# A change to a kernel

A Trainium2 kernel in raw Bass. Each change is traced through the code before it is run; then its result is given, and at the end why.

## The inputs

From the reference program:

~~~python
kernel_name = 'mk_conv_preact_d2_conv_nhwc128_db3f7d'
~~~

The reference program's inputs, by name, type and shape:

~~~text
x: float32 [64, 56, 56, 128]
L0_conv_qkv_w: float32 [128, 384]
L0_conv_qkv_b: float32 [384]
L0_conv_proj_w: float32 [128, 128]
L0_conv_proj_b: float32 [128]
L1_conv_qkv_w: float32 [128, 384]
L1_conv_qkv_b: float32 [384]
L1_conv_proj_w: float32 [128, 128]
L1_conv_proj_b: float32 [128]
L1_conv_bias_table: float32 [169, 4]
~~~

## The kernel

This version passes the check below. Parts that the changes do not touch are left out, as marked.

~~~python
from contextlib import ExitStack
import concourse.bass as bass
from concourse import mybir
F32 = mybir.dt.float32
ACT = mybir.ActivationFunctionType
ALU = mybir.AluOpType
AX = mybir.AxisListType
IMAGES, SIDE, CH = 64, 56, 128
WS, SHIFT, HEADS, GROUPS = 7, 3, 4, 32
HD = CH // HEADS
N = WS * WS
WPAD = 64
WINS = SIDE // WS
PAIRS = WINS // 2
STRIPS = SIDE // WS
TOK = WINS * N
PITCH = SIDE + SHIFT
ROWS_STRIP = WS * PITCH
IMG = PITCH * PITCH
RING = 3
TOTAL = IMAGES * STRIPS
LAG = 2 * STRIPS
LEAD = 2 * STRIPS
JT = 4
PT = TOK // JT
VW = HD + 1
GN_EPS = 1e-5
TABLE_SIDE = 2 * WS - 1
SCALE = {"A": float(CH) ** -0.5, "B": float(HD) ** -0.5}
STEPS = 2 * TOTAL
ALONE = LAG
SCHEDULE = [(-2, 2, False), (2, ALONE - 2, True), (ALONE - 2, ALONE + 4, False),
            (ALONE + 4, STEPS - ALONE - 2, True), (STEPS - ALONE - 2, STEPS - ALONE + 2, False),
            (STEPS - ALONE + 2, STEPS - 2, True), (STEPS - 2, STEPS + 2, False)]
def place(win):
    pp, w, a = win // 4, win // 2 % 2, win % 2
    return 2 * pp + a, w
class Step:
    def __init__(self, n, stream, strip, parity, part):
        self.n, self.stream, self.strip = n, stream, strip
        self.parity = parity
        self.part = part
        self.g = strip if stream == "A" else strip + LAG
        self.leads = stream == "A" or part == 2
def step_at(u):
    if u < 0 or u >= STEPS:
        return None
    if u < ALONE:
        return Step(u, "A", u, u % 2, 0)
    if u >= STEPS - ALONE:
        return Step(u, "B", u - TOTAL, u % 2, 2)
    if u % 2 == 0:
        return Step(u, "A", LAG + (u - ALONE) // 2, 0, 1)
    return Step(u, "B", (u - ALONE) // 2, 1, 1)
def later(step, it):
    rate = 1 if step.part == 1 else 2
    return Step(step.n + it * 2, step.stream, step.strip + it * rate, step.parity, step.part)
def walk(eng, body):
    for lo, hi, looped in SCHEDULE:
        if looped:
            with eng.Fori(0, (hi - lo) // 2) as it:
                for u in (lo, lo + 1):
                    body(*[later(step_at(u + k), it) for k in (-2, -1, 0, 1, 2)])
        else:
            for u in range(lo, hi):
                body(*[step_at(u + k) for k in (-2, -1, 0, 1, 2)])
def at_least(eng, sem, value):
    if not isinstance(value, int) or value > 0:
        eng.wait_ge(sem, value)
def when(eng, value, wanted, body):
    if isinstance(value, int):
        if value == wanted:
            body()
    else:
        with eng.If(value == wanted):
            body()
def ring_at(eng, strip):
    r = strip % (RING * STRIPS)
    gap = IMG - STRIPS * ROWS_STRIP
    if isinstance(strip, int):
        return r * ROWS_STRIP + (r // STRIPS) * gap
    r = eng.snap(r)
    return eng.snap(r * ROWS_STRIP + (r >> 3) * gap).with_bounds(min_val=0, max_val=RING * IMG - gap - ROWS_STRIP)
def rows(ring, off, col, width=SIDE, n=WS):
    v = ring[:, bass.ds(off + col, (n - 1) * PITCH + width)]
    return bass.AP(v.tensor, v.offset, [v.ap[0], [PITCH, n], [1, width]])
X_MEAN, X_VAR = 0, 1
X1_CHAN, X1_MEAN, X1_VAR = 0, 3, 5
def at_time(eng, step, phase, body):
    if step is None or not step.leads:
        return
    if isinstance(step.g, int):
        if STRIPS <= step.g < TOTAL + STRIPS:
            when(eng, step.g % STRIPS, phase, body)
    elif step.part == 1:
        when(eng, step.g & (STRIPS - 1), phase, body)
    else:
        when(eng, step.g, phase + (STRIPS if step.part == 0 else TOTAL), body)
def window_attention_layers(nc, x, qkv_w, qkv_b, proj_w, proj_b, bias_rev, mask, ident_in, group_in, out):
    with ExitStack() as ctx:
        ctx.enter_context(nc.allow_non_contiguous_dma("small loads of biases and the relative bias table"))
        def sb(name, shape):
            return ctx.enter_context(nc.sbuf_tensor(name, shape, F32))
        def sem(name):
            return ctx.enter_context(nc.semaphore(name))
        score_banks = ctx.enter_context(nc.psum_tensor("score_banks", [128, HEADS, 512], F32))
        q_bank, k_bank, v_bank, ot_bank = [
            ctx.enter_context(nc.psum_tensor(f"{b}_bank", [128, 512], F32)) for b in ("q", "k", "v", "ot")]
        y_bank = k_bank
        o_banks = [v_bank, ot_bank]
        swap_bank = score_banks[:, 2, :]
        stat_col = swap_bank[:, 508:509]
        ident = sb("ident", [128, 128])
# ... lines 114 to 119 left out
        mask_tab = sb("mask_tab", [128, 2 * PAIRS * N])
        bias_tab = sb("bias_tab", [128, HEADS * N])
        minus_half = sb("minus_half", [128, 1])
        eps = sb("eps", [128, 1])
        idle_dve = sb("idle_dve", [128, 1])
        zero = sb("zero", [128, 1])
        xr = sb("xr", [128, RING * IMG])
        x1r = sb("x1r", [128, RING * IMG])
# ... lines 128 to 132 left out
        logits = sb("logits", [128, HEADS, PAIRS, N])
        neg_max = sb("neg_max", [128, HEADS, PAIRS])
        probs = sb("probs", [128, HEADS, PAIRS, WPAD])
        probs_t = sb("probs_t", [128, 2, 2, 2, 2, N])
        sums = sb("sums", [128, 2, HEADS * 2])
        inv_sums = sb("inv_sums", [128, 2, HEADS * 2])
        o_sb = sb("o_sb", [128, PAIRS, CH])
# ... lines 140 to 142 left out
        bn = {s: sb(f"bn_{s}", [128, STRIPS * 6]) for s in "AB"}
# ... lines 144 to 153 left out
        bias_in = sem("bias_in")
# ... lines 155 to 158 left out
        x_stored = sem("x_stored")
# ... lines 160 to 162 left out
        q_done, k_done, v_done = sem("q_done"), sem("k_done"), sem("v_done")
        q_copied, k_copied = sem("q_copied"), sem("k_copied")
        v_copied0, v_copied1 = sem("v_copied0"), sem("v_copied1")
        scores_done = sem("scores_done")
        biased = sem("biased")
        max_done = sem("max_done")
        shifted = sem("shifted")
        exp_done = sem("exp_done")
        pt_done, pt_copied = sem("pt_done"), sem("pt_copied")
        o_done = sem("o_done")
        sums_safe, sums_inverted = sem("sums_safe"), sem("sums_inverted")
        o_scaled = sem("o_scaled")
        ot_done, ot_copied = sem("ot_done"), sem("ot_copied")
        y_done, y_taken = sem("y_done"), sem("y_taken")
        x1_written = sem("x1_written")
        y_swapped, y_staged, y_stored = sem("y_swapped"), sem("y_staged"), sem("y_stored")
# ... lines 179 to 187 left out
        def stat_matmul(pe, s, image):
            at_least(pe, chan_done[s], image + 1)
            nc.tensor.matmul(stat_col, group_avg[:, :], chan[s][:, 0:1], start=True, stop=True)\
                .then_inc(gmean_mm[s], 1)
        def spread_matmul(pe, s, image):
            at_least(pe, spread_out[s], image + 1)
            nc.tensor.matmul(stat_col, group_avg[:, :], spread[s][:, :], start=True, stop=True)\
                .then_inc(gvar_mm[s], 1)
        def mean_copy(act, s, image):
            at_least(act, gmean_mm[s], image + 1)
            nc.scalar.copy(gmean[s][:, :], stat_col).then_inc(gmean_out[s], 1)
        def var_copy(act, s, image):
            at_least(act, gvar_mm[s], image + 1)
            nc.scalar.activation(gvar[s][:, :], stat_col, ACT.Identity, bias=eps[:, :]).then_inc(gvar_out[s], 1)
        def image_before(t):
            return (t >> 3) - 1
        def v_half(step, a):
            src = v_bank[a * WPAD:(a + 1) * WPAD, :].rearrange("p (g h d) -> p g h d", g=4, h=HEADS)
            dst = v_bd[step.parity][a * WPAD:(a + 1) * WPAD].rearrange("p b w h a v -> p (b w) h a v")
            return dst[:, :, :, a, 0:HD], src
        def slot_of(c, parity=0):
            return c % 2 if isinstance(c, int) else parity
        block = ctx.enter_context(nc.Block())
        @block.sync
        def _(sp):
            def chunk(images, k):
                at = k * (TOK * CH)
                return bass.AP(images.tensor, at if isinstance(k, int) else sp.snap(at),
                               [[JT * CH, PT], [1, JT * CH]])
            def load(c, k, slot, swapped):
                src = chunk(x, k)
                if not isinstance(swapped, int):
                    swapped = sp.snap(swapped)
                at_least(sp, x_swapped, swapped)
                sp.dma_start(x_in[slot][:, :], src).then_inc(x_loaded[slot], 16)
            for slot in range(2):
                load(slot, slot, slot, 0)
# ... lines 225 to 232 left out
            def relative_bias(q):
                first = (WS - 1 - q // WS) * TABLE_SIDE + WS - 1 - q % WS
                src = bass.AP(bias_rev.tensor, bias_rev.offset + first,
                              [[TABLE_SIDE ** 2, 1], [TABLE_SIDE ** 2, HEADS], [TABLE_SIDE, WS], [1, WS]])
                dst = bias_tab[q:q + 1, :].rearrange("p (h a b) -> p h a b", h=HEADS, a=WS)
                sp.dma_start(dst, src).then_inc(bias_in, 16)
# ... lines 239 to 246 left out
            def step(before, prev, cur, nxt, after):
                if cur is not None and cur.stream == "A":
                    c = cur.strip + LEAD + 1
                    if isinstance(c, int):
                        if c < TOTAL + LEAD:
                            paired = c < LAG + LEAD
                            load(c, c % TOTAL, c % 2 if paired else 0, c - 1 if paired else c)
                    elif cur.part == 0:
                        load(c, c, 1 - cur.parity, c - 1)
                    else:
                        load(c, c % TOTAL, 0, c)
                if before is not None and before.stream == "B":
                    m = before.strip
                    at_least(sp, y_staged, m + 1)
                    sp.dma_start(chunk(out, m), out_st[:, :]).then_inc(y_stored, 16)
# ... lines 262 to 268 left out
            def pad_image(ring, img, done, to_low):
                off = img % RING * IMG
                own = SHIFT if to_low else 0
                for r0, c0, n, width, dr, dc in ((own, 0, SIDE, SHIFT, 0, 1), (0, own, SHIFT, SIDE, 1, 0),
                                                 (0, 0, SHIFT, SHIFT, 1, 1)):
                    first = rows(ring, off + r0 * PITCH, c0, width, n)
                    second = rows(ring, off + (r0 + dr * SIDE) * PITCH, c0 + dc * SIDE, width, n)
                    dst, src = (first, second) if to_low else (second, first)
                    nc.gpsimd.tensor_copy(dst, src).then_inc(done, 1)
# ... lines 278 to 291 left out
            def publish(s, normed):
                for to, of in ((cur_mean[s], gmean[s]), (cur_rstd[s], grstd[s])):
                    at_least(pool, norm_done, normed)
                    nc.gpsimd.tensor_tensor(to[:, :], of[:, :], zero[:, :], ALU.add).then_inc(stats_cur[s], 1)
# ... lines 296 to 301 left out
            def image(i, before, a_normed, b_normed):
                finish_stats("A", i + 1, before)
                if b_normed is not None:
                    pool.wait_ge(x1_written, i * STRIPS)
                    pad_image(x1r, i - 1, x1_padded, True)
                    finish_stats("B", i - 1, before + 3)
                publish("A", a_normed)
                if b_normed is not None:
                    publish("B", b_normed)
                pool.wait_ge(x_stored, (i + 3) * STRIPS)
                pad_image(xr, i + 2, x_padded, False)
# ... lines 313 to 321 left out
        def _(act):
# ... lines 323 to 325 left out
            def store_chunk(c, with_stats, step=None):
                def after_swap(copy, s, image):
                    at_least(act, x_swapped, c + 1)
                    copy(act, s, image)
                if step is not None:
                    at_time(act, step, X1_MEAN, lambda: after_swap(mean_copy, "B", image_before(step.g)))
                    at_time(act, step, X1_VAR, lambda: after_swap(var_copy, "B", image_before(step.g)))
                if with_stats:
                    when(act, c & 7, X_MEAN, lambda: after_swap(mean_copy, "A", image_before(c)))
                    when(act, c & 7, X_VAR, lambda: after_swap(var_copy, "A", image_before(c)))
                dst = rows(xr, ring_at(act, c), 0)
                dst = bass.AP(dst.tensor, dst.offset, [dst.ap[0], [PITCH, WS], [JT, SIDE // JT], [1, JT]])
                src = swap_bank[:, 0:TOK].rearrange("p (j r q) -> p r q j", j=JT, r=WS)
                at_least(act, x_swapped, c + 1)
                nc.scalar.copy(dst, src).then_inc(x_stored, 1)
            with act.Fori(0, STRIPS) as c:
                store_chunk(c, False)
            with act.Fori(STRIPS, LEAD) as c:
                store_chunk(c, True)
            def step(before, prev, cur, nxt, after):
                if nxt is not None:
                    s = nxt.stream
                    at_least(act, q_done, nxt.n + 1)
                    nc.scalar.activation(q_t[:, :], q_bank[:, 0:TOK], ACT.Identity,
                                         bias=b_q_scaled[s][:, :], scale=SCALE[s]).then_inc(q_copied, 1)
                    at_least(act, k_done, nxt.n + 1)
                    nc.scalar.activation(k_t[:, :], k_bank[:, 0:TOK], ACT.Identity,
                                         bias=b_qkv[s][:, 1:2]).then_inc(k_copied, 1)
                if cur is not None:
                    for hp in range(2):
                        at_least(act, pt_done, cur.n * 2 + hp + 1)
                        src = score_banks[:, hp, :].rearrange("p (b q) -> p b q", q=WPAD)[:, :, 0:N]
                        dst = probs_t[:, hp].rearrange("p a b w q -> p (a b w) q")
                        nc.scalar.copy(dst, src).then_inc(pt_copied, 1)
                if cur is not None and cur.stream == "A":
                    store_chunk(cur.strip + LEAD, True, cur)
                else:
                    at_time(act, cur, X1_MEAN, lambda: mean_copy(act, "B", image_before(cur.g)))
                    at_time(act, cur, X1_VAR, lambda: var_copy(act, "B", image_before(cur.g)))
                if before is not None and before.stream == "B":
                    m = before.strip
                    at_least(act, y_stored, m * 16)
                    at_least(act, y_swapped, m + 1)
                    nc.scalar.copy(out_st[:, :], score_banks[0:PT, 2, :]).then_inc(y_staged, 1)
                if nxt is not None:
                    at_least(act, v_done, nxt.n + 1)
                    nc.scalar.copy(*v_half(nxt, 0)).then_inc(v_copied0, 1)
                if prev is not None:
                    at_least(act, ot_done, prev.n + 1)
                    src = ot_bank[:, :].rearrange("p (w q) -> p w q", q=WPAD)[:, :, 0:N]\
                        .rearrange("p w (i j) -> p w i j", j=WS)
                    dst = o_t[:, :].rearrange("p (i w j) -> p w i j", w=WINS, j=WS)
                    nc.scalar.activation(dst, src, ACT.Identity, bias=b_qkv[prev.stream][:, 2:3])\
                        .then_inc(ot_copied, 1)
                if nxt is not None:
                    for hp in range(2):
                        at_least(act, shifted, nxt.n * 2 + hp + 1)
                        heads = slice(2 * hp, 2 * hp + 2)
                        nc.scalar.activation(
                            probs[:, heads].rearrange("p h j k -> p (h j) k")[:, :, 0:N],
                            logits[:, heads].rearrange("p h j k -> p (h j) k"), ACT.Exp).then_inc(exp_done, 1)
            walk(act, step)
        @block.vector
        def _(dve):
            for buf in (bias_tab, probs, xn[0], xn[1], v_bd[0]):
                shape = " ".join("abcdefg"[:len(buf.shape) - 1])
                nc.vector.memset(buf[:].rearrange(f"p {shape} -> p ({shape})"), 0.0)
            nc.vector.memset(v_bd[1][:].rearrange("p a b c d e -> p (a b c d e)"), 0.0).then_inc(buffers_set, 1)
            dve.wait_ge(buffers_set, 1)
            nc.vector.memset(eps[:, :], GN_EPS)
            for i in range(2):
                for a in range(2):
                    ones = v_bd[i][a * WPAD:(a + 1) * WPAD].rearrange("p b w h a v -> p (b w h) a v")
                    nc.vector.memset(ones[:, :, a, HD:VW], 1.0)
            dve.wait_ge(consts_in, 16 * 11)
            nc.vector.tensor_scalar(b_q_scaled["A"][:, :], b_qkv["A"][:, 0:1], SCALE["A"], None, ALU.mult)
            nc.vector.tensor_scalar(b_q_scaled["B"][:, :], b_qkv["B"][:, 0:1], SCALE["B"], None, ALU.mult)\
                .then_inc(buffers_set, 1)
            for b in (q_bank, k_bank, v_bank, ot_bank):
                nc.vector.memset(b[:, :], 0.0)
            nc.vector.memset(score_banks[:, :, :].rearrange("p h c -> p (h c)"), 0.0).then_inc(banks_set, 1)
            def chunk_stats(c):
                at_least(dve, x_stored, c + 1)
                nc.vector.bn_stats(bn["A"][:, bass.ds((c & 7) * 6, 6)], rows(xr, ring_at(dve, c), 0))\
                    .then_inc(bn_done["A"], 1)
            def channel_stats(s, count):
                at_least(dve, bn_done[s], count)
                nc.vector.memset(idle_dve[:, :], 0.0)
                nc.vector.bn_aggr(chan[s][:, :], bn[s][:, :]).then_inc(chan_done[s], 1)
            for first in (0, STRIPS):
                with dve.Fori(first, first + STRIPS) as c:
                    chunk_stats(c)
                if first == 0:
                    channel_stats("A", STRIPS)
            dve.wait_ge(stats_cur["A"], 2)
            channel_stats("A", 2 * STRIPS)
            def normalise(st):
                s, strip = st.stream, st.strip
                at_least(dve, v_done, st.n - 1)
                img = strip >> 3
                at_least(dve, stats_cur[s], img * 2 + 2)
                at_least(dve, x_padded if s == "A" else x1_padded, img * 3 + 3)
                off = ring_at(dve, strip)
                start = SHIFT * PITCH + SHIFT if s == "A" else 0
                v = rows(xr if s == "A" else x1r, off + start, 0)
                src = bass.AP(v.tensor, v.offset, [v.ap[0], [WS, WINS], [PITCH, WS], [1, WS]])
                dst = xn[st.parity][:, :].rearrange("p (w q) -> p w q", q=WPAD)[:, :, 0:N]\
                    .rearrange("p w (i j) -> p w i j", j=WS)
                nc.vector.tensor_scalar(dst, src, cur_mean[s][:, :], cur_rstd[s][:, :],
                                        ALU.subtract, ALU.mult).then_inc(norm_done, 1)
            def scores_to_logits(st):
                for hp in range(2):
                    heads = slice(2 * hp, 2 * hp + 2)
                    n = st.n * 2 + hp + 1
                    if st.stream == "A":
                        last = (st.strip & 7) + 1 >> 3
                        table = mask_tab[:, bass.ds(last * (PAIRS * N), PAIRS * N)]
                        table = bass.AP(table.tensor, table.offset, [table.ap[0], [0, 2], [1, PAIRS * N]])
                        src = score_banks[:, heads, 0:PAIRS * N]
                        dst = logits[:, heads].rearrange("p h j k -> p h (j k)")
                    else:
                        if hp == 0:
                            at_least(dve, bias_in, (N + 1) * 16)
                        table = bias_tab[:, 2 * hp * N:(2 * hp + 2) * N]
                        table = bass.AP(table.tensor, table.offset, [table.ap[0], [N, 2], [0, PAIRS], [1, N]])
                        src = score_banks[:, heads, 0:PAIRS * N].rearrange("p h (j k) -> p h j k", k=N)
                        dst = logits[:, heads]
                    at_least(dve, scores_done, n)
                    nc.vector.tensor_tensor(dst, src, table, ALU.add).then_inc(biased, 1)
                    at_least(dve, biased, n)
                    rows_of = logits[:, heads].rearrange("p h j k -> p (h j) k")
                    top = neg_max[:, heads].rearrange("p h j -> p (h j)")
                    nc.vector.tensor_reduce(top, rows_of, AX.X, ALU.max, negate=True).then_inc(max_done, 1)
                    at_least(dve, max_done, n)
                    nc.vector.tensor_tensor(
                        rows_of, rows_of,
                        bass.AP(top.tensor, top.offset, [top.ap[0], [1, 2 * PAIRS], [0, N]]),
                        ALU.add).then_inc(shifted, 1)
            def add_residual(st):
                s = st.stream
                off = ring_at(dve, st.strip)
                at_least(dve, y_done, st.n + 1)
                y = y_bank[:, 0:TOK].rearrange("p (i c) -> p i c", i=WS)
                if s == "A":
                    place = off + SHIFT * PITCH
                    nc.vector.scalar_tensor_tensor(
                        rows(x1r, place, SHIFT), y, b_proj[s][:, :], rows(xr, place, SHIFT),
                        ALU.add, ALU.add).then_inc(y_taken, 1)
                    at_least(dve, y_taken, st.n + 1)
                    nc.vector.bn_stats(bn[s_x1][:, bass.ds((st.strip & 7) * 6, 6)],
                                       rows(x1r, place, SHIFT)).then_inc(x1_written, 1)
                else:
                    nc.vector.scalar_tensor_tensor(
                        y_t[:, :].rearrange("p (i c) -> p i c", i=WS), y, b_proj[s][:, :],
                        rows(x1r, off, 0), ALU.add, ALU.add).then_inc(y_taken, 1)
            s_x1 = "B"
            def scale_outputs(st):
                for pp in range(2):
                    n = st.n * 2 + pp + 1
                    o = o_banks[pp][:, 0:HEADS * 2 * VW].rearrange("p (g v) -> p g v", v=VW)
                    at_least(dve, o_done, n)
                    nc.vector.tensor_scalar(sums[:, pp, :], o[:, :, HD], 0.5, None, ALU.max)\
                        .then_inc(sums_safe, 1)
                    at_least(dve, sums_safe, n)
                    nc.vector.reciprocal(inv_sums[:, pp, :], sums[:, pp, :]).then_inc(sums_inverted, 1)
                    at_least(dve, sums_inverted, n)
                    inv = inv_sums[:, pp, :]
                    inv = bass.AP(inv.tensor, inv.offset, [inv.ap[0], [2, HEADS], [1, 2], [0, HD]])
                    nc.vector.tensor_tensor(
                        o_sb[:, 2 * pp:2 * pp + 2, :].rearrange("p a (h d) -> p h a d", h=HEADS),
                        o[:, :, 0:HD].rearrange("p (h a) d -> p h a d", h=HEADS), inv, ALU.mult)\
                        .then_inc(o_scaled, 1)
            def step(before, prev, cur, nxt, after):
                if nxt is not None:
                    at_least(dve, v_done, nxt.n + 1)
                    nc.vector.tensor_copy(*v_half(nxt, 1)).then_inc(v_copied1, 1)
                chunk = cur.strip + LEAD if cur is not None and cur.stream == "A" else None
                if chunk is not None:
                    chunk_stats(chunk)
                if after is not None:
                    normalise(after)
                if chunk is not None:
                    when(dve, chunk & 7, STRIPS - 1, lambda: channel_stats("A", chunk + 1))
                if nxt is not None:
                    scores_to_logits(nxt)
                if prev is not None:
                    add_residual(prev)
                at_time(dve, cur, X1_CHAN, lambda: channel_stats_x1(cur))
                if cur is not None:
                    scale_outputs(cur)
            def channel_stats_x1(cur):
                at_least(dve, x1_written, (cur.g >> 3) * STRIPS)
                nc.vector.memset(idle_dve[:, :], 0.0)
                nc.vector.bn_aggr(chan["B"][:, :], bn["B"][:, :]).then_inc(chan_done["B"], 1)
            walk(dve, step)
        @block.tensor
        def _(pe):
# ... lines 523 to 525 left out
            def swap_chunk(c, slot, loaded, with_stats):
                if with_stats:
                    when(pe, c & 7, X_MEAN, lambda: stat_matmul(pe, "A", image_before(c)))
                    when(pe, c & 7, X_VAR, lambda: spread_matmul(pe, "A", image_before(c)))
                at_least(pe, x_loaded[slot], loaded)
                for j in range(JT):
                    last = nc.tensor.transpose(swap_bank[:, j * PT:(j + 1) * PT],
                                               x_in[slot][:, j * CH:(j + 1) * CH], ident[0:PT, 0:PT])
                last.then_inc(x_swapped, 1)
            def first_chunks(half_c):
                for slot in range(2):
                    c = half_c * 2 + slot
                    at_least(pe, x_stored, c)
                    swap_chunk(c, slot, half_c * 16 + 16, not isinstance(c, int))
            first_chunks(0)
            with pe.Fori(1, LEAD // 2) as half_c:
                first_chunks(half_c)
            pe.wait_ge(x_stored, LEAD)
            def step(before, prev, cur, nxt, after):
                if nxt is not None:
# ... lines 546 to 552 left out
                    nc.tensor.matmul(k_bank[:, 0:TOK], w[:, CH:2 * CH], moving, start=True, stop=True)\
                        .then_inc(k_done, 1)
                if cur is not None:
                    for hp in range(2):
                        at_least(pe, exp_done, cur.n * 2 + hp + 1)
                        for h2 in range(2):
                            for pp in range(2):
                                b = h2 * 2 + pp
                                last = nc.tensor.transpose(
                                    score_banks[:, hp, b * 128:(b + 1) * 128],
                                    probs[:, 2 * hp + h2, 2 * pp:2 * pp + 2, :].rearrange("p j k -> p (j k)"),
                                    ident[:, :])
                        last.then_inc(pt_done, 1)
                if cur is not None:
                    image = image_before(cur.g)
                    def mean_b():
                        stat_matmul(pe, "B", image)
                        if cur.stream == "B":
                            at_least(pe, gmean_out["B"], image + 1)
                    def var_b():
                        spread_matmul(pe, "B", image)
                        if cur.stream == "B":
                            at_least(pe, gvar_out["B"], image + 1)
# ... lines 576 to 586 left out
                if before is not None and before.stream == "B":
                    at_least(pe, y_taken, before.n + 1)
                    for j in range(JT):
                        last = nc.tensor.transpose(score_banks[0:PT, 2, j * CH:(j + 1) * CH],
                                                   y_t[:, j::JT], ident[:, :])
                    last.then_inc(y_swapped, 1)
                if nxt is not None:
                    at_least(pe, o_scaled, (nxt.n - 2) * 2 + 1)
                    for b in range(WINS // 2):
                        last = nc.tensor.matmul(v_bank[:, b * CH:(b + 1) * CH],
                                                tokens[:, b * 2 * WPAD:(b + 1) * 2 * WPAD],
                                                w[:, 2 * CH:3 * CH], start=True, stop=True)
                    last.then_inc(v_done, 1)
                if prev is not None:
                    at_least(pe, o_scaled, prev.n * 2 + 2)
                    for j in range(PAIRS):
                        first = (4 * (j // 2) + j % 2) * WPAD
                        dst = ot_bank[:, first:first + 3 * WPAD]
                        dst = bass.AP(dst.tensor, dst.offset, [dst.ap[0], [2 * WPAD, 2], [1, WPAD]])
                        last = nc.tensor.transpose(dst, o_sb[:, j, :], ident[:, :])
                    last.then_inc(ot_done, 1)
                if nxt is not None:
                    at_least(pe, q_copied, nxt.n + 1)
                    at_least(pe, k_copied, nxt.n + 1)
                    at_least(pe, pt_copied, nxt.n * 2)
                    for hp in range(2):
                        if hp == 1:
                            if cur is not None and cur.stream == "A":
                                at_least(pe, x_stored, cur.strip + LEAD + 1)
                            if before is not None and before.stream == "B":
                                at_least(pe, y_staged, before.strip + 1)
                        for win in range(WINS):
                            j, half = place(win)
                            for h in (2 * hp, 2 * hp + 1):
                                last = nc.tensor.matmul(
                                    score_banks[half * WPAD:half * WPAD + N, h, j * N:(j + 1) * N],
                                    q_t[h * HD:(h + 1) * HD, win * N:(win + 1) * N],
                                    k_t[h * HD:(h + 1) * HD, win * N:(win + 1) * N], start=True, stop=True)
                        last.then_inc(scores_done, 1)
                if prev is not None:
                    at_least(pe, ot_copied, prev.n + 1)
                    nc.tensor.matmul(y_bank[:, 0:TOK], w_proj[prev.stream][:, :], o_t[:, :],
                                     start=True, stop=True).then_inc(y_done, 1)
                if cur is not None:
                    at_least(pe, pt_copied, cur.n * 2 + 2)
# ... lines 632 to 634 left out
                    for pp in range(2):
                        for h in range(HEADS):
                            for half in range(2):
                                last = nc.tensor.matmul(
                                    o_banks[pp][half * WPAD:half * WPAD + N, h * 2 * VW:(h + 1) * 2 * VW],
                                    probs_t[:, h // 2, h % 2, pp, half, :],
                                    v_bd[cur.parity][:, pp, half, h].rearrange("p a v -> p (a v)"),
                                    start=True, stop=True)
                        last.then_inc(o_done, 1)
            walk(pe, step)
def kernel(x, L0_conv_qkv_w, L0_conv_qkv_b, L0_conv_proj_w, L0_conv_proj_b,
           L1_conv_qkv_w, L1_conv_qkv_b, L1_conv_proj_w, L1_conv_proj_b, L1_conv_bias_table):
    import numpy as np
    import concourse.bacc as bacc
    from concourse.bass_utils import run_bass_kernel_spmd
    region = np.zeros((SIDE, SIDE), np.int32)
    cuts = (slice(0, -WS), slice(-WS, -SHIFT), slice(-SHIFT, None))
    for a, rs in enumerate(cuts):
        for b, cs in enumerate(cuts):
            region[rs, cs] = 3 * a + b
    mask = np.zeros((128, 2, PAIRS, N), np.float32)
    for last in range(2):
        for win in range(WINS):
            r = region[(STRIPS - 1) * last * WS:((STRIPS - 1) * last + 1) * WS,
                       win * WS:(win + 1) * WS].reshape(-1)
            pair, half = place(win)
            q = half * WPAD
            mask[q:q + N, last, pair] = np.where(r[:, None] != r[None, :], -1e9, 0.0)
    feeds = {
        "x": x, "mask": mask.reshape(128, -1), "ident": np.eye(128, dtype=np.float32),
        "group": np.kron(np.eye(GROUPS), np.full((CH // GROUPS,) * 2, GROUPS / CH)).astype(np.float32),
        "bias_rev": np.ascontiguousarray(np.asarray(L1_conv_bias_table)[::-1].T),
        "qkv_w_A": L0_conv_qkv_w, "qkv_b_A": L0_conv_qkv_b, "proj_w_A": L0_conv_proj_w, "proj_b_A": L0_conv_proj_b,
        "qkv_w_B": L1_conv_qkv_w, "qkv_b_B": L1_conv_qkv_b, "proj_w_B": L1_conv_proj_w, "proj_b_B": L1_conv_proj_b,
    }
    feeds = {k: np.ascontiguousarray(v) for k, v in feeds.items()}
    nc = bacc.Bacc("TRN2", target_bir_lowering=False, num_devices=1)
    d = {k: nc.dram_tensor(f"in_{k}", v.shape, mybir.dt.from_np(v.dtype), kind="ExternalInput").ap()
         for k, v in feeds.items()}
    out = nc.dram_tensor("out", feeds["x"].shape, F32, kind="ExternalOutput").ap()
    window_attention_layers(
        nc, d["x"], {s: d[f"qkv_w_{s}"] for s in "AB"}, {s: d[f"qkv_b_{s}"] for s in "AB"},
        {s: d[f"proj_w_{s}"] for s in "AB"}, {s: d[f"proj_b_{s}"] for s in "AB"},
        d["bias_rev"], d["mask"], d["ident"], d["group"], out)
    r = run_bass_kernel_spmd(nc, [{f"in_{k}": v for k, v in feeds.items()}], core_ids=[0])
    return r.results[0]["out"]
~~~

## The check

Each version is built for the chip and then run in the instruction-level simulator with its race detector on. The run must end, and the outputs must be finite and agree with the reference within bounds. A version can fail by a data race, a semaphore race, a deadlock, NaN or inf, wrong values, a read of memory that it has not written, or a refusal by the build. The simulator fills memory that was never written with NaN and refuses most reads of bytes that still belong to an earlier tile.

## Change 1, to the kernel above

~~~diff
--- before.py
+++ after.py
@@ -29,6 +29,7 @@
 SCALE = {"A": float(CH) ** -0.5, "B": float(HD) ** -0.5}
 STEPS = 2 * TOTAL
 ALONE = LAG
+HP_ORDER = (1, 0)
 SCHEDULE = [(-2, 2, False), (2, ALONE - 2, True), (ALONE - 2, ALONE + 4, False),
             (ALONE + 4, STEPS - ALONE - 2, True), (STEPS - ALONE - 2, STEPS - ALONE + 2, False),
             (STEPS - ALONE + 2, STEPS - 2, True), (STEPS - 2, STEPS + 2, False)]
@@ -104,10 +105,11 @@
         def sem(name):
             return ctx.enter_context(nc.semaphore(name))
         score_banks = ctx.enter_context(nc.psum_tensor("score_banks", [128, HEADS, 512], F32))
-        q_bank, k_bank, v_bank, ot_bank = [
-            ctx.enter_context(nc.psum_tensor(f"{b}_bank", [128, 512], F32)) for b in ("q", "k", "v", "ot")]
+        q_bank, k_bank = [ctx.enter_context(nc.psum_tensor(f"{b}_bank", [128, 512], F32)) for b in ("q", "k")]
+        o_banks = ctx.enter_context(nc.psum_tensor("o_banks", [128, 2, 512], F32))
         y_bank = k_bank
-        o_banks = [v_bank, ot_bank]
+        v_bank, ot_bank = o_banks[:, 0, :], o_banks[:, 1, :]
+        o_groups = o_banks[:, :, 0:HEADS * 2 * VW].rearrange("p b (g v) -> p b g v", v=VW)
         swap_bank = score_banks[:, 2, :]
         stat_col = swap_bank[:, 508:509]
         ident = sb("ident", [128, 128])
@@ -202,7 +204,7 @@
         def image_before(t):
             return (t >> 3) - 1
         def v_half(step, a):
-            src = v_bank[a * WPAD:(a + 1) * WPAD, :].rearrange("p (g h d) -> p g h d", g=4, h=HEADS)
+            src = o_banks[a * WPAD:(a + 1) * WPAD, 0, :].rearrange("p (g h d) -> p g h d", g=4, h=HEADS)
             dst = v_bd[step.parity][a * WPAD:(a + 1) * WPAD].rearrange("p b w h a v -> p (b w) h a v")
             return dst[:, :, :, a, 0:HD], src
         def slot_of(c, parity=0):
@@ -351,12 +353,6 @@
                     at_least(act, k_done, nxt.n + 1)
                     nc.scalar.activation(k_t[:, :], k_bank[:, 0:TOK], ACT.Identity,
                                          bias=b_qkv[s][:, 1:2]).then_inc(k_copied, 1)
-                if cur is not None:
-                    for hp in range(2):
-                        at_least(act, pt_done, cur.n * 2 + hp + 1)
-                        src = score_banks[:, hp, :].rearrange("p (b q) -> p b q", q=WPAD)[:, :, 0:N]
-                        dst = probs_t[:, hp].rearrange("p a b w q -> p (a b w) q")
-                        nc.scalar.copy(dst, src).then_inc(pt_copied, 1)
                 if cur is not None and cur.stream == "A":
                     store_chunk(cur.strip + LEAD, True, cur)
                 else:
@@ -372,14 +368,20 @@
                     nc.scalar.copy(*v_half(nxt, 0)).then_inc(v_copied0, 1)
                 if prev is not None:
                     at_least(act, ot_done, prev.n + 1)
-                    src = ot_bank[:, :].rearrange("p (w q) -> p w q", q=WPAD)[:, :, 0:N]\
+                    src = ot_bank.rearrange("p (w q) -> p w q", q=WPAD)[:, :, 0:N]\
                         .rearrange("p w (i j) -> p w i j", j=WS)
                     dst = o_t[:, :].rearrange("p (i w j) -> p w i j", w=WINS, j=WS)
                     nc.scalar.activation(dst, src, ACT.Identity, bias=b_qkv[prev.stream][:, 2:3])\
                         .then_inc(ot_copied, 1)
-                if nxt is not None:
-                    for hp in range(2):
-                        at_least(act, shifted, nxt.n * 2 + hp + 1)
+                if cur is not None:
+                    for k, hp in enumerate(HP_ORDER):
+                        at_least(act, pt_done, cur.n * 2 + k + 1)
+                        src = score_banks[:, hp, :].rearrange("p (b q) -> p b q", q=WPAD)[:, :, 0:N]
+                        dst = probs_t[:, hp].rearrange("p a b w q -> p (a b w) q")
+                        nc.scalar.copy(dst, src).then_inc(pt_copied, 1)
+                if nxt is not None:
+                    for k, hp in enumerate(HP_ORDER):
+                        at_least(act, shifted, nxt.n * 2 + k + 1)
                         heads = slice(2 * hp, 2 * hp + 2)
                         nc.scalar.activation(
                             probs[:, heads].rearrange("p h j k -> p (h j) k")[:, :, 0:N],
@@ -401,8 +403,8 @@
             nc.vector.tensor_scalar(b_q_scaled["A"][:, :], b_qkv["A"][:, 0:1], SCALE["A"], None, ALU.mult)
             nc.vector.tensor_scalar(b_q_scaled["B"][:, :], b_qkv["B"][:, 0:1], SCALE["B"], None, ALU.mult)\
                 .then_inc(buffers_set, 1)
-            for b in (q_bank, k_bank, v_bank, ot_bank):
-                nc.vector.memset(b[:, :], 0.0)
+            for b in (q_bank[:, :], k_bank[:, :], v_bank, ot_bank):
+                nc.vector.memset(b, 0.0)
             nc.vector.memset(score_banks[:, :, :].rearrange("p h c -> p (h c)"), 0.0).then_inc(banks_set, 1)
             def chunk_stats(c):
                 at_least(dve, x_stored, c + 1)
@@ -433,34 +435,55 @@
                     .rearrange("p w (i j) -> p w i j", j=WS)
                 nc.vector.tensor_scalar(dst, src, cur_mean[s][:, :], cur_rstd[s][:, :],
                                         ALU.subtract, ALU.mult).then_inc(norm_done, 1)
-            def scores_to_logits(st):
-                for hp in range(2):
-                    heads = slice(2 * hp, 2 * hp + 2)
-                    n = st.n * 2 + hp + 1
-                    if st.stream == "A":
-                        last = (st.strip & 7) + 1 >> 3
-                        table = mask_tab[:, bass.ds(last * (PAIRS * N), PAIRS * N)]
+            def of_heads(hp):
+                return slice(2 * hp, 2 * hp + 2)
+            def in_bank(hp):
+                return score_banks[:, of_heads(hp), 0:PAIRS * N]
+            def add_table(st, k):
+                hp = HP_ORDER[k]
+                n = st.n * 2 + k + 1
+                if st.stream == "A":
+                    def mask_last():
+                        table = mask_tab[:, PAIRS * N:2 * PAIRS * N]
                         table = bass.AP(table.tensor, table.offset, [table.ap[0], [0, 2], [1, PAIRS * N]])
-                        src = score_banks[:, heads, 0:PAIRS * N]
-                        dst = logits[:, heads].rearrange("p h j k -> p h (j k)")
-                    else:
-                        if hp == 0:
-                            at_least(dve, bias_in, (N + 1) * 16)
-                        table = bias_tab[:, 2 * hp * N:(2 * hp + 2) * N]
-                        table = bass.AP(table.tensor, table.offset, [table.ap[0], [N, 2], [0, PAIRS], [1, N]])
-                        src = score_banks[:, heads, 0:PAIRS * N].rearrange("p h (j k) -> p h j k", k=N)
-                        dst = logits[:, heads]
+                        nc.vector.tensor_tensor(in_bank(hp), in_bank(hp), table, ALU.add).then_inc(biased, 1)
+                    def mask_usual():
+                        half, cols = slice(WPAD, WPAD + N), slice((PAIRS - 1) * N, PAIRS * N)
+                        table = mask_tab[half, cols]
+                        table = bass.AP(table.tensor, table.offset, [table.ap[0], [0, 2], [1, N]])
+                        bank = score_banks[half, of_heads(hp), cols]
+                        nc.vector.tensor_tensor(bank, bank, table, ALU.add).then_inc(biased, 1)
+                    last = (st.strip & 7) + 1 >> 3
                     at_least(dve, scores_done, n)
-                    nc.vector.tensor_tensor(dst, src, table, ALU.add).then_inc(biased, 1)
-                    at_least(dve, biased, n)
-                    rows_of = logits[:, heads].rearrange("p h j k -> p (h j) k")
-                    top = neg_max[:, heads].rearrange("p h j -> p (h j)")
-                    nc.vector.tensor_reduce(top, rows_of, AX.X, ALU.max, negate=True).then_inc(max_done, 1)
-                    at_least(dve, max_done, n)
-                    nc.vector.tensor_tensor(
-                        rows_of, rows_of,
-                        bass.AP(top.tensor, top.offset, [top.ap[0], [1, 2 * PAIRS], [0, N]]),
-                        ALU.add).then_inc(shifted, 1)
+                    nc.vector.memset(idle_dve[:, :], 0.0)
+                    when(dve, last, 1, mask_last)
+                    when(dve, last, 0, mask_usual)
+                else:
+                    if k == 0:
+                        at_least(dve, bias_in, (N + 1) * 16)
+                    table = bias_tab[:, 2 * hp * N:(2 * hp + 2) * N]
+                    table = bass.AP(table.tensor, table.offset, [table.ap[0], [N, 2], [0, PAIRS], [1, N]])
+                    at_least(dve, scores_done, n)
+                    nc.vector.tensor_tensor(logits[:, of_heads(hp)],
+                                            in_bank(hp).rearrange("p h (j k) -> p h j k", k=N), table, ALU.add)\
+                        .then_inc(biased, 1)
+            def scores_of(st, k):
+                hp = HP_ORDER[k]
+                if st.stream == "A":
+                    return in_bank(hp).rearrange("p h (j k) -> p h j k", k=N)
+                return logits[:, of_heads(hp)]
+            def row_max(st, k):
+                n = st.n * 2 + k + 1
+                at_least(dve, biased, n)
+                nc.vector.tensor_reduce(neg_max[:, of_heads(HP_ORDER[k])], scores_of(st, k), AX.X, ALU.max,
+                                        negate=True).then_inc(max_done, 1)
+            def subtract_max(st, k):
+                n = st.n * 2 + k + 1
+                at_least(dve, max_done, n)
+                top = neg_max[:, of_heads(HP_ORDER[k])]
+                top = bass.AP(top.tensor, top.offset, [top.ap[0], [PAIRS, 2], [1, PAIRS], [0, N]])
+                nc.vector.tensor_tensor(logits[:, of_heads(HP_ORDER[k])], scores_of(st, k), top, ALU.add)\
+                    .then_inc(shifted, 1)
             def add_residual(st):
                 s = st.stream
                 off = ring_at(dve, st.strip)
@@ -471,48 +494,58 @@
                     nc.vector.scalar_tensor_tensor(
                         rows(x1r, place, SHIFT), y, b_proj[s][:, :], rows(xr, place, SHIFT),
                         ALU.add, ALU.add).then_inc(y_taken, 1)
-                    at_least(dve, y_taken, st.n + 1)
-                    nc.vector.bn_stats(bn[s_x1][:, bass.ds((st.strip & 7) * 6, 6)],
-                                       rows(x1r, place, SHIFT)).then_inc(x1_written, 1)
                 else:
                     nc.vector.scalar_tensor_tensor(
                         y_t[:, :].rearrange("p (i c) -> p i c", i=WS), y, b_proj[s][:, :],
                         rows(x1r, off, 0), ALU.add, ALU.add).then_inc(y_taken, 1)
-            s_x1 = "B"
+            def x1_stats(st):
+                at_least(dve, y_taken, st.n + 1)
+                nc.vector.bn_stats(bn["B"][:, bass.ds((st.strip & 7) * 6, 6)],
+                                   rows(x1r, ring_at(dve, st.strip) + SHIFT * PITCH, SHIFT)).then_inc(x1_written, 1)
+            def clamp_sums(st):
+                at_least(dve, o_done, st.n + 1)
+                nc.vector.tensor_scalar(sums[:, :, :], o_groups[:, :, :, HD], 0.5, None, ALU.max)\
+                    .then_inc(sums_safe, 1)
             def scale_outputs(st):
-                for pp in range(2):
-                    n = st.n * 2 + pp + 1
-                    o = o_banks[pp][:, 0:HEADS * 2 * VW].rearrange("p (g v) -> p g v", v=VW)
-                    at_least(dve, o_done, n)
-                    nc.vector.tensor_scalar(sums[:, pp, :], o[:, :, HD], 0.5, None, ALU.max)\
-                        .then_inc(sums_safe, 1)
-                    at_least(dve, sums_safe, n)
-                    nc.vector.reciprocal(inv_sums[:, pp, :], sums[:, pp, :]).then_inc(sums_inverted, 1)
-                    at_least(dve, sums_inverted, n)
-                    inv = inv_sums[:, pp, :]
-                    inv = bass.AP(inv.tensor, inv.offset, [inv.ap[0], [2, HEADS], [1, 2], [0, HD]])
-                    nc.vector.tensor_tensor(
-                        o_sb[:, 2 * pp:2 * pp + 2, :].rearrange("p a (h d) -> p h a d", h=HEADS),
-                        o[:, :, 0:HD].rearrange("p (h a) d -> p h a d", h=HEADS), inv, ALU.mult)\
-                        .then_inc(o_scaled, 1)
+                at_least(dve, sums_safe, st.n + 1)
+                nc.vector.reciprocal(inv_sums[:, :, :], sums[:, :, :]).then_inc(sums_inverted, 1)
+                at_least(dve, sums_inverted, st.n + 1)
+                inv = inv_sums[:, :, :]
+                inv = bass.AP(inv.tensor, inv.offset, [inv.ap[0], [2 * HEADS, 2], [1, 2 * HEADS], [0, HD]])
+                nc.vector.tensor_tensor(
+                    o_sb[:, :, :].rearrange("p (b a) (h d) -> p b (a h) d", b=2, h=HEADS),
+                    o_groups[:, :, :, 0:HD], inv, ALU.mult).then_inc(o_scaled, 1)
             def step(before, prev, cur, nxt, after):
                 if nxt is not None:
                     at_least(dve, v_done, nxt.n + 1)
                     nc.vector.tensor_copy(*v_half(nxt, 1)).then_inc(v_copied1, 1)
                 chunk = cur.strip + LEAD if cur is not None and cur.stream == "A" else None
+                if nxt is not None:
+                    add_table(nxt, 0)
+                if after is not None:
+                    normalise(after)
+                if nxt is not None:
+                    row_max(nxt, 0)
                 if chunk is not None:
                     chunk_stats(chunk)
-                if after is not None:
-                    normalise(after)
+                if nxt is not None:
+                    subtract_max(nxt, 0)
                 if chunk is not None:
                     when(dve, chunk & 7, STRIPS - 1, lambda: channel_stats("A", chunk + 1))
                 if nxt is not None:
-                    scores_to_logits(nxt)
+                    add_table(nxt, 1)
+                    row_max(nxt, 1)
                 if prev is not None:
                     add_residual(prev)
-                at_time(dve, cur, X1_CHAN, lambda: channel_stats_x1(cur))
+                if nxt is not None:
+                    subtract_max(nxt, 1)
+                if cur is not None:
+                    clamp_sums(cur)
+                if prev is not None and prev.stream == "A":
+                    x1_stats(prev)
                 if cur is not None:
                     scale_outputs(cur)
+                at_time(dve, cur, X1_CHAN, lambda: channel_stats_x1(cur))
             def channel_stats_x1(cur):
                 at_least(dve, x1_written, (cur.g >> 3) * STRIPS)
                 nc.vector.memset(idle_dve[:, :], 0.0)
@@ -553,18 +586,8 @@
                     nc.tensor.matmul(k_bank[:, 0:TOK], w[:, CH:2 * CH], moving, start=True, stop=True)\
                         .then_inc(k_done, 1)
                 if cur is not None:
-                    for hp in range(2):
-                        at_least(pe, exp_done, cur.n * 2 + hp + 1)
-                        for h2 in range(2):
-                            for pp in range(2):
-                                b = h2 * 2 + pp
-                                last = nc.tensor.transpose(
-                                    score_banks[:, hp, b * 128:(b + 1) * 128],
-                                    probs[:, 2 * hp + h2, 2 * pp:2 * pp + 2, :].rearrange("p j k -> p (j k)"),
-                                    ident[:, :])
-                        last.then_inc(pt_done, 1)
-                if cur is not None:
                     image = image_before(cur.g)
+                    at_least(pe, shifted, cur.n * 2 + 1)
                     def mean_b():
                         stat_matmul(pe, "B", image)
                         if cur.stream == "B":
@@ -591,30 +614,41 @@
                                                    y_t[:, j::JT], ident[:, :])
                     last.then_inc(y_swapped, 1)
                 if nxt is not None:
-                    at_least(pe, o_scaled, (nxt.n - 2) * 2 + 1)
+                    at_least(pe, o_scaled, nxt.n - 1)
                     for b in range(WINS // 2):
-                        last = nc.tensor.matmul(v_bank[:, b * CH:(b + 1) * CH],
+                        last = nc.tensor.matmul(o_banks[:, 0, b * CH:(b + 1) * CH],
                                                 tokens[:, b * 2 * WPAD:(b + 1) * 2 * WPAD],
                                                 w[:, 2 * CH:3 * CH], start=True, stop=True)
                     last.then_inc(v_done, 1)
                 if prev is not None:
-                    at_least(pe, o_scaled, prev.n * 2 + 2)
+                    at_least(pe, o_scaled, prev.n + 1)
                     for j in range(PAIRS):
                         first = (4 * (j // 2) + j % 2) * WPAD
-                        dst = ot_bank[:, first:first + 3 * WPAD]
+                        dst = o_banks[:, 1, first:first + 3 * WPAD]
                         dst = bass.AP(dst.tensor, dst.offset, [dst.ap[0], [2 * WPAD, 2], [1, WPAD]])
                         last = nc.tensor.transpose(dst, o_sb[:, j, :], ident[:, :])
                     last.then_inc(ot_done, 1)
+                if cur is not None:
+                    for k, hp in enumerate(HP_ORDER):
+                        at_least(pe, exp_done, cur.n * 2 + k + 1)
+                        for h2 in range(2):
+                            for pp in range(2):
+                                b = h2 * 2 + pp
+                                last = nc.tensor.transpose(
+                                    score_banks[:, hp, b * 128:(b + 1) * 128],
+                                    probs[:, 2 * hp + h2, 2 * pp:2 * pp + 2, :].rearrange("p j k -> p (j k)"),
+                                    ident[:, :])
+                        last.then_inc(pt_done, 1)
                 if nxt is not None:
                     at_least(pe, q_copied, nxt.n + 1)
                     at_least(pe, k_copied, nxt.n + 1)
-                    at_least(pe, pt_copied, nxt.n * 2)
-                    for hp in range(2):
-                        if hp == 1:
-                            if cur is not None and cur.stream == "A":
-                                at_least(pe, x_stored, cur.strip + LEAD + 1)
-                            if before is not None and before.stream == "B":
-                                at_least(pe, y_staged, before.strip + 1)
+                    if cur is not None and cur.stream == "A":
+                        at_least(pe, x_stored, cur.strip + LEAD + 1)
+                    if before is not None and before.stream == "B":
+                        at_least(pe, y_staged, before.strip + 1)
+                    for hp in HP_ORDER:
+                        if hp == 0:
+                            at_least(pe, pt_copied, nxt.n * 2)
                         for win in range(WINS):
                             j, half = place(win)
                             for h in (2 * hp, 2 * hp + 1):
@@ -635,12 +669,12 @@
                     for pp in range(2):
                         for h in range(HEADS):
                             for half in range(2):
+                                of_pairs = o_groups[half * WPAD:half * WPAD + N, pp, h::HEADS, :]
                                 last = nc.tensor.matmul(
-                                    o_banks[pp][half * WPAD:half * WPAD + N, h * 2 * VW:(h + 1) * 2 * VW],
-                                    probs_t[:, h // 2, h % 2, pp, half, :],
+                                    of_pairs, probs_t[:, h // 2, h % 2, pp, half, :],
                                     v_bd[cur.parity][:, pp, half, h].rearrange("p a v -> p (a v)"),
                                     start=True, stop=True)
-                        last.then_inc(o_done, 1)
+                    last.then_inc(o_done, 1)
             walk(pe, step)
 def kernel(x, L0_conv_qkv_w, L0_conv_qkv_b, L0_conv_proj_w, L0_conv_proj_b,
            L1_conv_qkv_w, L1_conv_qkv_b, L1_conv_proj_w, L1_conv_proj_b, L1_conv_bias_table):
~~~

### Trace

1. The diff's hunks in order.
   - `HP_ORDER = (1, 0)`: heads 2,3 (banks 2,3) come first.
   - v and ot banks become one two-bank tensor `o_banks`, plus `o_groups`.
   - `v_half` reads `o_banks[.., 0, :]`.
   - ACT: `pt` copies move behind the v and ot copies; exp follows `HP_ORDER`.
   - DVE memsets take APs.
   - `scores_to_logits` is split into `add_table`, `row_max`, `subtract_max`; stream A masks in place in PSUM and reads PSUM until `subtract_max`.
   - `x1_stats`, `clamp_sums`, `scale_outputs` are split; `sums_safe`, `sums_inverted`, `o_scaled`, `o_done` count one per step.
   - DVE `step` is reordered.
   - PE: transposes of `probs` move behind v and ot; a `shifted` wait is added; score waits change; output columns use `h::HEADS`.

2. Layout. `o_groups[.., pp, h::HEADS, :]` takes groups g = h and h+4, that is g = 4a+h, each 33 columns, matching the moving operand's `(a v)` = 66. `o_sb` as `b (a h) d` has strides a: 128, h: 32, so (a h) merges to 8 steps of 32. `inv` is [8,2],[1,8],[0,32], the same g order. Each matmul's output lies in one bank (264 of 512 columns), and each has `start=True` and is complete in itself, so a cleared written-bit loses no sum. Consistent.

3. Mask. For a usual strip only columns from 49 on are cut, so only window 7 mixes regions. `place(7)` gives pp=1, w=1, a=1: j=3, half=1. `mask_usual` covers partitions 64..112, columns 147..195: exactly that block. For strip 7, `last` = 1 and the whole table is added. Exactly one branch increments `biased`. Each add takes one PSUM tensor and one SBUF tensor, as the PSUM rules demand, and `row_max` waits on `biased`.

4. New counts. `clamp_sums` waits `o_done` n+1; `scale_outputs` waits n+1 twice; PE waits `o_scaled, nxt.n - 1` before v and `prev.n + 1` before ot. At step u both mean `o_scaled` >= u, which the scaling of step u-1 supplies. Right for one increment per step.

5. Cycle? PE order at u: v(u+1), ot(u-1), transposes(u), scores(u+1), y(u-1), outputs(u). ACT order: q/k copies, chunk store, v copy, ot copy, pt copies, exp(u+1). DVE: add_table(u+1,0) after scores, residual(u-1) after y, subtract_max(u+1,1), clamp after outputs(u). Transposes(u) need exp(u), which ACT issues at u-1. No backward wait shows in the printed lines. `x1_stats(prev)` precedes `channel_stats_x1`, so its count is reached.

6. Does the swap bank stay safe, now that stream A scores are read there until `subtract_max`? Banks 2,3 belong to hp=1, which is k=0. PE waits `shifted, cur.n * 2 + 1` before the stats, chunk and y_t transposes; that count is the last read of banks 2,3 for cur. Closed by that line.

7. Do the transposes of `probs` overwrite scores still being read? With k=0, hp=1, the write goes to `score_banks[:, hp, ...]`, bank 1. The wait is `at_least(pe, exp_done, cur.n * 2 + k + 1)`, which covers only the exp of heads 2,3. That exp waited `shifted, nxt.n * 2 + k + 1`, so only heads 2,3 have left PSUM. Bank 1 holds head 1, belonging to hp=0, k=1. For stream A, `add_table(.,1)`, `row_max(.,1)` and `subtract_max(.,1)` all access banks 0,1 on DVE. The exp wait does not order them.

8. Another line may order them. In a middle step, say u=10: DVE at u=9 issues `subtract_max(10,1)`, then `scale_outputs(9)`, giving `o_scaled` = 10. PE at u=10 waits `o_scaled` >= 10 before v and ot, hence before transposes(10). The Trainium skill's PSUM page calls VectorE's queue strict FIFO, and the reciprocal's waits also lie between. So a middle step is closed.

9. First trip. At u=0, cur is step 0, nxt step 1, prev None. `at_least(pe, o_scaled, nxt.n - 1)` has value 0, so `at_least` emits nothing. The ot branch is skipped because `prev is not None` fails. No `scale_outputs` exists before step 0. PE's printed waits before the first transpose are then `shifted` >= 1 and `exp_done` >= 1, and `x_loaded`, with `chan_done["A"]` for the statistics matmul, if the chunk swap is there.

10. DVE at u=-1, nxt = step 0, stream A: after `subtract_max(0,0)` raises `shifted` to 1, it still has `add_table(0,1)` (writing columns in bank 1), `row_max(0,1)` reading banks 0,1 and `subtract_max(0,1)` reading them again. The last two each cover 2·4·49 = 392 elements. ACT meanwhile runs one exp of 392 elements, raises `exp_done` to 1, and PE may transpose four 128-column blocks into bank 1. `shifted` = 2 is waited on by ACT for the second exp only, and PE asks `exp_done` >= 2 only before the hp=0 transposes. So PE's write to bank 1 is unordered with DVE's read of bank 1.

11. Could left-out lines order it? Lines 546-552 prepare q and k of step 1, and 576-586 hold the chunk swap. Step 1's normalised tokens are made by `normalise(after)` at u=-1, between `add_table(0,0)` and `row_max(0,0)`, so a wait on them would not cover k=1. Those lines and 523-525 are not visible; the printed chain contains no wait reaching `subtract_max(0,1)`.

12. Timing of the same trip. The exp of 392 elements by the Trainium skill's ScalarE page is about 0.51 µs (186 ns + 0.833 per element). DVE's two 392-element operations with a PSUM input at 1x take more than 0.4 µs each by clock alone, plus fixed cost and the mask. PE has a chunk swap and the v matmuls first, but these start at `shifted` = 1 and can overlap the exp. Overlap is likely though not certain; for an order-based detector it is immaterial. The PSUM page also calls a TensorE write against a VectorE read in one bank and quadrant a collision.

13. Related place: v(1) at u=0 overwrites bank 0 of `o_banks`, while ACT's copy of v(0) at u=-1 was formerly ordered by the transposes' `exp_done` waits. Those now come after v, and `o_scaled` emits nothing at u=0. DVE's half is covered by `shifted` >= 1; ACT's half has no printed wait before v(1). From step 1 on the outputs of the previous step intervene, with their own waits partly in left-out lines 632-634. A second possible start-up race.

14. Weighing. Arithmetic, counts and operand shapes hold, and no cycle shows. The fault met first is at the start: bank 1 transposed over while DVE still reads head 1 of step 0, because the reversed head order no longer matches the bank that receives the transposes and the `o_scaled` wait that helps later is absent at step 0. The forecast is a data race; wrong values would follow only if the run went on.

Verdict before the run: it fails with a data race (chance of passing: 15 in 100).

### Result

The version failed with a data race.

~~~text
PsumBankConflict: PSUM bank conflict (core 0): PE WRITE(o_banks) and the earlier Activation READ(o_banks) both use PSUM bank 6, partitions 0-31, and nothing orders them: the earlier instruction is Activation instruction #21 and engine PE is only synchronized with Activation instructions through #20.
Prior Instruction I-558 : ACT TensorCopy wait:S[v_done]>=1 out=[dt.float32@v_bd0_set:[[1056, 64], [66, 16], [1, 32]]] in=[dt.float32@o_banks_set:[[1024, 64], [1, 512]]]  update:S[v_copied0]++1
Current Instruction I-2700 :  PE Matmult out=[dt.float32@o_banks_set:[[1024, 128], [1, 128]]] in=[dt.float32@w_qkv_A_set+256:[[384, 128], [1, 128]], dt.float32@xn1_set:[[512, 128], [1, 128]]] start_tensor_calc=True stop_tensor_calc=True tile_size=(128, 128) tile_position=(0, 0) 
~~~

## Trying a fix

Step 13 found this: bank 6 is `o_banks[:, 0, :]`, ACT #21 (I-558) copies v(0), PE I-2700 writes v(1). PE needs `v_copied0` >= `nxt.n` there. The bank 1 fault of steps 7 to 10 is separate and needs `shifted` >= `cur.n * 2 + 2`.

~~~diff
--- before.py
+++ after.py
@@ -616,4 +616,5 @@
                 if nxt is not None:
                     at_least(pe, o_scaled, nxt.n - 1)
+                    at_least(pe, v_copied0, nxt.n)
                     for b in range(WINS // 2):
                         last = nc.tensor.matmul(o_banks[:, 0, b * CH:(b + 1) * CH],
@@ -630,4 +631,5 @@
                     last.then_inc(ot_done, 1)
                 if cur is not None:
+                    at_least(pe, shifted, cur.n * 2 + 2)
                     for k, hp in enumerate(HP_ORDER):
                         at_least(pe, exp_done, cur.n * 2 + k + 1)
~~~

Copying v(0) raises `v_copied0` to 1, the value v(1) awaits. The second `shifted` of a step follows its last DVE read of banks 0 and 1. Both increments belong to the preceding walk step, so no cycle appears, and later increments depend on PE work behind the waits. The remaining risk is another lost ordering from moving the transposes, perhaps around the left-out q, k and output waits; a pass is more likely than not. Chance of passing: 77 in 100.

The patched version failed with a data race.

~~~text
RaceCondition: Single-core race (core 0)
WRITE(idle_dve) without proper synchronization with prior op WRITE(idle_dve) which is DVE instruction #167, but this WRITE is only synchronized with DVE instructions through #165.
Prior Instruction I-1710 : DVE Memset wait:S[bn_done_A]>=R[DVE_tmp_1679] out=[dt.float32@idle_dve_set:[[1, 128], [1, 1]]] mode=Const constant=0 
Current Instruction I-1717 : DVE Memset wait:S[scores_done]>=R[DVE_tmp_1713] out=[dt.float32@idle_dve_set:[[1, 128], [1, 1]]] mode=Const constant=0 
~~~

### A second try, on top of the first

The bank 6 fault is gone; the run got past step 0 and shows another fault, which it hid. Both instructions write `idle_dve` on DVE. Prior I-1710, #167, is the memset of `channel_stats("A", ...)`, waiting on `bn_done`; current I-1717 is the memset that change 1 placed in `add_table`, waiting on `scores_done`. It is synchronized only through #165. `step` calls `add_table(nxt, 1)` right after `channel_stats`, and the awaited scores do not depend on that memset. The same slip exists where `channel_stats_x1`, now last in a step, is followed by `add_table(nxt, 0)`. A repair can order these writes or separate them. The cell holds no data, so a cell of its own for `add_table` cures both; its own memsets are separated by `biased` waits.

~~~diff
--- before.py
+++ after.py
@@ -125,4 +125,5 @@
         eps = sb("eps", [128, 1])
         idle_dve = sb("idle_dve", [128, 1])
+        idle_table = sb("idle_table", [128, 1])
         zero = sb("zero", [128, 1])
         xr = sb("xr", [128, RING * IMG])
@@ -456,5 +457,5 @@
                     last = (st.strip & 7) + 1 >> 3
                     at_least(dve, scores_done, n)
-                    nc.vector.memset(idle_dve[:, :], 0.0)
+                    nc.vector.memset(idle_table[:, :], 0.0)
                     when(dve, last, 1, mask_last)
                     when(dve, last, 0, mask_usual)
~~~

Writes to `idle_table` come only from `add_table`, and each is followed by a `row_max` wait on a later `biased` increment before the next. Writes to `idle_dve` by the two statistics routines lie several strips apart with waits between. The new tensor adds four bytes of data per partition; a full SBUF is the small risk. A further fault beyond the first image, hidden so far, is the larger one, but the recounted DVE orderings show none. Chance of passing: 77 in 100.

The patched version passed the check.

The run confirms that all three additions together meet the check; it was not run on a chip. The `v_copied0` wait cures the reported fault, and `idle_table` removes the write conflict without dropping a hunk. No run tested the `shifted` wait alone. It orders the first transposes behind `subtract_max(0, 1)`, the pair of steps 7 to 10. Nothing reads `idle_dve` or `idle_table`, so the cell of its own changes no output: for that second fault the patch only quiets the check, while the `v_copied0` wait orders two accesses that a chip could let collide. "several strips apart" is false: `channel_stats` at strip 7 is followed by `channel_stats_x1` at strip 8.

## Why change 1 failed

The rule for bank 6, from the message, is that PE's write needs an order behind ACT's read. Before the change the `probs` transposes stood ahead of the v matmuls, and the exp that they awaited is one that ACT, a strict FIFO by the Trainium skill's PSUM page, issues after the v copy.

The rule for `idle_dve`, from the second message, is that a second DVE write of the same cell also needs, after the first, a wait that reaches it or an explicit drain. Before the change `add_table` and its memset did not exist, and within the walk the waits on `biased`, `max_done` and the sums lay between one statistics memset and the next. Both writes store the same zero, so no value was at stake.

On a chip a TensorE write during a ScalarE read of one bank and quadrant raises PSUM_COLLISION by the PSUM page. Here scores and several DVE passes lie between, so overlap is unlikely but not excluded (not run).

The trace in hindsight. The outcome was reached by a wrong cause first: the trace rested its forecast on bank 1, while the message names `o_banks`. Step 13 names the reported pair but calls it "A second possible start-up race".

Step 14 is false: "The fault met first is at the start: bank 1 transposed over". At u=0 PE issues the v matmuls before the transposes, so the v pair is met first, as step 5's own order shows.

Steps 4 and 10 hold when recomputed: `o_scaled` >= u and 392 elements. The bank 1 hazard of steps 7 to 10 stands on the printed lines but no message names it; the patched version closes it with `shifted, cur.n * 2 + 2`. Steps 11 and 13 partly rested on left-out lines; the result settles step 13's doubt for v.

The trace passed over the new memset in `add_table`. Step 1 lists the splits and the reordering of DVE's `step`, but no step asks what else writes `idle_dve`, and the second run stopped there.

To carry over. When a block of PE work is moved behind another, list every wait that moved with it and check at the first trip, where `at_least` emits nothing, which earlier readers of a reused PSUM bank those waits alone had ordered; then rank hazards in PE's issue order. Check a scratch cell that gains a writer in the same way, even when all its writers are on one engine.
